# A change to a kernel

A Trainium2 kernel in raw Bass. Each change is traced through the code before it is run; then its result is given, and at the end why.

## The inputs

From the reference program:

~~~python
kernel_name = 'mk_seq_postln_d2_jaxref_r8_4c3368'
~~~

The reference program's inputs, by name, type and shape:

~~~text
L0_attn_x: float32 [4, 1024, 128]
L0_attn_w_qkv: float32 [8, 16, 48]
L0_attn_w_proj: float32 [8, 16, 16]
L0_attn_b_proj: float32 [128]
L0_ffn_W_router: float32 [128, 8]
L0_ffn_b_router: float32 [8]
L0_ffn_W1: float32 [8, 128, 512]
L0_ffn_b1: float32 [8, 512]
L0_ffn_W2: float32 [8, 512, 128]
L0_ffn_b2: float32 [8, 128]
L1_attn_a: float32 [128]
L1_attn_b: float32 [128]
L1_attn_out_w: float32 [128, 128]
L1_attn_out_b: float32 [128]
L1_attn_n1_w: float32 [128]
L1_attn_n2_w: float32 [128]
L1_attn_w1_w: float32 [512, 128]
L1_attn_w1_b: float32 [512]
L1_attn_w2_w: float32 [512, 128]
L1_attn_w2_b: float32 [512]
L1_attn_w3_w: float32 [128, 512]
L1_attn_w3_b: float32 [128]
L1_ffn_wqkv: float32 [2, 128, 1536]
L1_ffn_q_scale: float32 [2, 64]
L1_ffn_k_scale: float32 [2, 64]
L1_ffn_wo: float32 [2, 512, 128]
L1_ffn_ln_g: float32 [2, 128]
L1_ffn_ln_b: float32 [2, 128]
L1_ffn_w1: float32 [2, 128, 682]
L1_ffn_b1: float32 [2, 682]
L1_ffn_w2: float32 [2, 341, 128]
L1_ffn_b2: float32 [2, 128]
~~~

## The kernel

This version passes the check below. Parts that the changes do not touch are left out, as marked.

~~~python
from contextlib import ExitStack
import numpy as np
import concourse.bass as bass
from concourse import mybir
ALU = mybir.AluOpType
ACT = mybir.ActivationFunctionType
AX = mybir.AxisListType
F32 = mybir.dt.float32
BF16 = mybir.dt.bfloat16
U32 = mybir.dt.uint32
P = 128
B, N, C = 4, 1024, 128
T = B * N
NT = T // P
NS = T // 512
TB = N // P
H0, D0, G0 = 16, 8, 8
HG = 4
NG = B * H0 // HG
# ... lines 20 to 23 left out
NE, FE = 8, 512
HE = FE // P
HID1 = 512
H1 = HID1 // P
# ... lines 28 to 35 left out
EPS = 1e-5
class Chain:
    def __init__(self, eng, sem, settled):
        self.settled = settled
        self.eng, self.sem, self.base, self.n, self.done = eng, sem, 0, 0, 0
    def loop(self, turn, per):
        self.done += self.n
        self.base, self.n, self.per = self.done + turn * per, 0, per
    def close(self, turns):
        assert self.n == self.per, (self.n, self.per)
        self.done += turns * self.per
        self.base, self.n = self.done, 0
    def link(self, ins, settle=False):
        self.n += 1
        ins.then_inc(self.sem, 1)
        self.eng.wait_ge(self.sem, self.base + self.n)
        if settle:
            self.settle()
    def settle(self):
        self.eng.nop().then_inc(self.settled, 1)
# ... lines 56 to 65 left out
def network_kernel(nc, d, out):
    ctx = ExitStack()
    with ctx:
# ... lines 69 to 72 left out
        def sb(name, shape, dt=F32, at=ctx):
            return at.enter_context(nc.sbuf_tensor(name, shape, dt))
        PS = ctx.enter_context(nc.psum_tensor("PS", [P, 8, 512], F32))
        parts_dram = nc.dram_tensor("parts_dram", [2, 3, B * P, N], BF16, kind="Internal").ap()
        max_dram = nc.dram_tensor("max_dram", [NBUF, 3, HG * N], BF16, kind="Internal").ap()
        x_tm = sb("x_tm", [P, NT, C])
        ident = sb("ident", [P, P])
        identb = sb("identb", [P, P], BF16)
        o_all = sb("o_all", [P, NG, 2, HG, HG * D0])
        neghalf = sb("neghalf", [P, 8])
# ... lines 83 to 89 left out
        cols1 = sb("cols1", [P, 4])
        a_tanh = sb("a_tanh", [P, 1])
# ... lines 92 to 94 left out
        at = ExitStack()
# ... lines 96 to 105 left out
        pre = ExitStack()
        xcm = sb("xcm", [P, T], at=pre)
        qk32 = sb("qk32", [P, 2, 2, N], at=pre)
        parts = sb("parts", [P, 2, 2, 3, N], BF16, at=pre)
        res = sb("res", [P, N], at=pre)
        pre.close()
        probs = sb("probs", [P, 2, HG, N], at=at)
        at.close()
        rt = ExitStack()
        x_cm = sb("x_cm", [P, T], at=rt)
        w_all = sb("w_all", [P, NT, NE], at=rt)
        w1s = sb("w1s", [P, NE, FE], at=rt)
        w2s = sb("w2s", [P, NE, HE, C], at=rt)
        hid = sb("hid", [P, 2, HE, 512], at=rt)
        pj = ExitStack()
        ost = sb("ost", [P, 2, 4, C], at=pj)
        ocm = sb("ocm", [P, 2, 512], at=pj)
        y1 = sb("y1", [P, 2, 4, C], at=pj)
        xs = sb("xs", [P, 2, 4, C], at=pj)
        xc = sb("xc", [P, 2, 512], at=pj)
        st6 = sb("st6", [P, 2, 4, 6], at=pj)
        mv = sb("mv", [P, 2, 4, 2], at=pj)
        rstd = sb("rstd", [P, 2, 4], at=pj)
        lg = sb("lg", [P, 2, 4, NE], at=pj)
        v8 = sb("v8", [P, 2, 4, 8], at=pj)
        ix8 = sb("ix8", [P, 2, 4, 8], U32, at=pj)
        ixf = sb("ixf", [P, 2, 4, 2], at=pj)
        gap = sb("gap", [P, 2, 4], at=pj)
        e2 = sb("e2", [P, 2, 4], at=pj)
        wpair = sb("wpair", [P, 2, 3, 4], at=pj)
        hot = sb("hot", [P, 2, 2, 4, NE], at=pj)
# ... lines 137 to 165 stand in the diff
        n_all = o_all[:].rearrange("p g a t c -> p (g a t c)")
        wl = sb("wl", [P, L2, 3 * INNER], at=lo)
        wo = sb("wo", [P, L2, PAIRS, C], at=lo)
        ff1 = sb("ff1", [P, L2, 2, HF * P], at=lo)
        ff2 = sb("ff2", [P, L2, HF, C], at=lo)
        ffb1 = sb("ffb1", [P, L2, 2, HF], at=lo)
        ffb2 = sb("ffb2", [P, L2, C], at=lo)
# ... lines 173 to 177 left out
        yl = sb("yl", [P, 2, 4, C], at=lo)
        xl = sb("xl", [P, 2, 4, C], at=lo)
# ... lines 180 to 205 left out
        (const_ready, blocks_zeroed, weights_loaded, x_loaded) = \
            sems("const_ready blocks_zeroed weights_loaded x_loaded")
# ... lines 208 to 214 left out
        (ost_ready, oT_done, ocm_ready, proj_done, sum_ready, var_ready, rstd_ready, x1_ready, x1T_done) = \
            sems("ost_ready oT_done ocm_ready proj_done sum_ready var_ready rstd_ready x1_ready x1T_done")
        (xc_ready, route_done, gap_ready, e2_ready, wts_ready, wT_done, wT_ready, b2_done, acc_ready) = \
            sems("xc_ready route_done gap_ready e2_ready wts_ready wT_done wT_ready b2_done acc_ready")
        (cm_ready, experts_loaded, out_stored) = \
            sems("cm_ready experts_loaded out_stored")
# ... lines 221 to 223 left out
        (up_done, relu_done, down_done, moe_added) = \
            sems("up_done relu_done down_done moe_added")
        (mid_loaded, yin_ready, var2_ready, rstd2_ready, xr_ready, xrT_done, u_ready, scanned, ssm_done) = \
            sems("mid_loaded yin_ready var2_ready rstd2_ready xr_ready xrT_done u_ready scanned ssm_done")
        (x3_done, xrT2_done, xn_ready, z_ready, tanh_ready) = \
# ... lines 229 to 245 left out
        parts_stored = [[sem(f"parts_stored{b}_{w}") for w in "qk"] for b in range(B)]
# ... lines 247 to 249 left out
        RING, VALUES = 5, 3
        BODY_USES = len(ring_uses(True, True, True))
        NFULL = NG - 4
        WEIGHTS = 16 * (2 * G0 + 7)
# ... lines 254 to 273 left out
        def norm_stats(dve, ch, src, st, mvx, h, ready, square=None):
            for t in range(4):
                ins = dve.bn_stats(st[:, h, t, :], src[:, t, :])
            ch.link(ins, settle=True)
            for t in range(4):
                ins = dve.bn_aggr(mvx[:, h, t, :], st[:, h, t, :])
            if square is not None:
                ch.link(ins)
                ch.link(dve.tensor_tensor(square[:, h, :], mvx[:, h, :, 0], mvx[:, h, :, 0], ALU.mult))
                ins = dve.tensor_tensor(mvx[:, h, :, 1], mvx[:, h, :, 1], square[:, h, :], ALU.add)
            ins.then_inc(ready, 1)
        def rstds(pool, ch, pairs, base, ready, done, mvx, r):
            def pair(i):
                ch.loop(i, 2)
                for h in range(2):
                    pool.wait_ge(ready, base + i * 2 + h + 1)
                    ch.settle()
                    ch.link(pool.tensor_scalar(r[:, h, :], mvx[:, h, :, 1], EPS, None, ALU.add))
                    pool.tensor_tensor(r[:, h, :], r[:, h, :], neghalf[:, 0:4], ALU.pow).then_inc(done, 1)
            with pool.Fori(0, pairs) as i:
                pair(i)
            ch.close(pairs)
        def turn4(pe, bank, src, done):
            for t in range(4):
                mm = pe.transpose(PS[:, bank, t * P:(t + 1) * P], src(t), ident[:])
            mm.then_inc(done, 1)
        def four(bank):
            return PS[:, bank, :].rearrange("p (t c) -> p t c", t=4)
        def every4(row):
# ... lines 303 to 308 stand in the diff
                tile(b, 1, None if last else (b + 1, 0))
            with eng.Fori(0, B - 1) as b:
                if ch is not None:
                    ch.loop(b, 2 * per)
                both(b, False)
            if ch is not None:
                ch.close(B - 1)
            both(B - 1, True)
        NORMED = 3
        def tile_steps(eng, step, ch=None, per=0):
            for i in range(4):
                step(i, i, True, i >= 1, i >= 2)
            with eng.Fori(0, NT // 4 - 2) as it:
                if ch is not None:
                    ch.loop(it, 4 * per)
# ... lines 324 to 329 left out
        def settle(eng):
            eng.nop().then_inc(act_settled, 1)
        def wait(eng, what, value):
            if not isinstance(value, int) or value > 0:
                eng.wait_ge(what, value)
        block = ctx.enter_context(nc.Block())
        @block.sync
        def _(sp):
            for b in range(B):
                sp.dma_start(xcm[:, b * N:(b + 1) * N], d["x_cm"][:, b * N:(b + 1) * N]).then_inc(xcm_loaded[b], 16)
                if b == 0:
                    sp.wait_ge(blocks_zeroed, 2)
                    for g in range(G0):
                        c = C // G0
                        sp.dma_start(wq_bd[g * c:(g + 1) * c, 3 * g * c:3 * (g + 1) * c], d["w_qkv"][g])\
                          .then_inc(weights_loaded, 16)
                        sp.dma_start(wp_bd[g * c:(g + 1) * c, g * c:(g + 1) * c], d["w_proj"][g])\
                          .then_inc(weights_loaded, 16)
            sp.dma_start(x_tm[:], d["x_tm"]).then_inc(x_loaded, 16)
            sp.dma_start(bp_row[:], d["b_proj"].partition_broadcast(P)).then_inc(weights_loaded, 16)
            sp.dma_start(wr[:], d["w_router"]).then_inc(weights_loaded, 16)
            sp.dma_start(br_row[:], d["b_router"].partition_broadcast(P)).then_inc(weights_loaded, 16)
            sp.dma_start(b2s[:], d["moe_b2"]).then_inc(weights_loaded, 16)
            sp.dma_start(b1c[:], d["moe_b1"]).then_inc(weights_loaded, 16)
            sp.dma_start(cols1[:], d["cols1"]).then_inc(weights_loaded, 16)
            sp.dma_start(iota8[:], d["iota8"].partition_broadcast(P)).then_inc(weights_loaded, 16)
            for b in range(B):
                for w in range(2):
                    sp.wait_ge(split, 8 * b + 4 * w + 4)
                    sp.dma_start(parts_dram[w, :, b * P:(b + 1) * P, :].rearrange("s r t -> r s t"),
                                 parts[:, b % 2, w, :, :]).then_inc(parts_stored[b][w], 16)
            for stored in parts_stored:
                for one in stored:
                    sp.wait_ge(one, 16)
            sp.wait_ge(rows_filled, 3)
            def load_stack(g, u):
                for i in range(3):
                    for j in range(3):
                        r = (3 * i + j) * D0
                        for dst, w, part in ((qst, 0, i), (kst, 1, j)):
                            src = parts_dram[w, part, bass.ds(g * (HG * D0), HG * D0), :]\
                                .rearrange("(h d) t -> d h t", d=D0)
                            sp.dma_start(dst[r:r + D0, u, :, :], src).then_inc(stack_loaded[u], 16)
            def turn_max(it, u, used):
                sp.wait_ge(ring_used, used)
                sp.dma_start(max_dram[u].rearrange("s (r t) -> (s r) t", t=P), mT[:]).then_inc(max_stored, 16)
                sp.wait_ge(max_stored, 16 * (it * NBUF + u) + 16)
                sp.dma_start(qst[ZROWS:SROWS, u, :, :], max_dram[u].rearrange("s (h t) -> s h t", h=HG))\
# ... lines 378 to 381 left out
            def body(it, u, used, phase, nxt, aft):
                if aft:
                    it2, u2 = later(it, u, 2)
                    sp.wait_ge(st_ready, (it * NBUF + u) * (2 * HG * TB) + 1)
                    load_stack(it2 * NBUF + u2, u2)
                if nxt:
                    it1, u1 = later(it, u, 1)
                    turn_max(it1, u1, used + 32 + 16 * aft + 1)
            attention_bodies(sp, body)
            sp.wait_ge(out_norm, 2 * NG + 1)
# ... lines 392 to 398 stand in the diff
                sp.dma_start(dst, src).then_inc(mid_loaded, 16)
            sp.wait_ge(z_added, NS + 1)
            for dst, src in ((wl[:], d["wqkv"]), (wo[:], d["wo"]), (ff1[:], d["ff1"]), (ff2[:], d["ff2"]), (ffb1[:], d["ffb1"]),
                             (ffb2[:], d["ffb2"].partition_broadcast(P)), (lgb[:], d["lgb"]), (mask[:], d["mask"]),
                             (rot[:], d["rot"]), (qks[:], d["qks"].partition_broadcast(P))):
                sp.dma_start(dst, src).then_inc(late_loaded, 16)
            sp.wait_ge(kept, LNS + NS)
            sp.dma_start(out, x_tm[:]).then_inc(out_stored, 16)
            sp.wait_ge(out_stored, 16)
        @block.gpsimd
        def _(pool):
# ... lines 410 to 416 left out
            pool.memset(neghalf[:], -0.5).then_inc(const_ready, 1)
# ... lines 418 to 420 left out
                                   pattern=[[-1, P]], channel_multiplier=1).then_inc(const_ready, 1)
            ch.link(pool.memset(vaug[:], 0.0))
            ch.link(pool.memset(vaug[:, :, :, :, D0:D0 + 1], 1.0))
            pool.nop().then_inc(vaug_filled, 1)
            ch.link(pool.memset(qst[64:ZROWS, :, :, :].bitcast(F32), 0.0))
            pool.nop().then_inc(rows_filled, 1)
# ... lines 427 to 443 stand in the diff
            pool.nop().then_inc(late_filled, 1)
            for l in range(L2):
                def step(i, r, proj, scores, output):
                    n, u = l * NT + i, r % 2
                    if proj:
                        pool.wait_ge(qpart_ready, n + 1)
                        wait(pool, qT_done, n)
                        pool.tensor_tensor(qkr[:, 0, :], prod[:, 0, 0, :], prod[:, 0, 1, :], ALU.add).then_inc(q_rot, 1)
                        pool.wait_ge(kpart_ready, n + 1)
                        ch.link(pool.tensor_tensor(ksum[:], prod[:, 1, 0, :], prod[:, 1, 1, :], ALU.add))
                        pool.wait_ge(ssq_ready, 2 * n + 1)
                        ch.settle()
# ... lines 456 to 468 left out
                        pool.tensor_tensor(rqk[:, u, 0, :], rin[:, 0, :],
                                           neghalf[:, 0:1].broadcast_to([P, H2]), ALU.pow).then_inc(rqk_ready, 1)
# ... lines 471 to 474 left out
        def _(act):
# ... lines 476 to 501 left out
            act.wait_ge(split, 8 * B)
# ... lines 503 to 518 left out
            def prepare(k, b, h):
                n = b * 2 + h
                if k == 0:
                    act.wait_ge(oT_done, n + 1)
                    act.activation(ocm[:, h, :], PS[:, TURNS, :], ACT.Copy).then_inc(ocm_ready, 1)
                if k == 2:
                    act.wait_ge(x1T_done, n + 1)
                    act.activation(xc[:, h, :], PS[:, TURNS, :], ACT.Copy).then_inc(xc_ready, 1)
                    act.activation(x_cm[:, bass.ds(b * N + h * 512, 512)], PS[:, TURNS, :], ACT.Copy)\
                       .then_inc(cm_ready, 1)
                if k == 3:
                    act.wait_ge(gap_ready, n + 1)
                    act.activation(e2[:, h, :], gap[:, h, :], ACT.Exp).then_inc(e2_ready, 1)
                if k == 4:
                    act.wait_ge(wT_done, n + 1)
                    act.activation(wT[:, h, :], PS[0:NE, TURNS, :], ACT.Copy).then_inc(wT_ready, 1)
# ... lines 535 to 541 stand in the diff
                    for t in range(HE):
# ... lines 543 to 561 stand in the diff
                    act.wait_ge(gate_done, i * H1 + t + 1)
                    act.activation(sg[:, t % 2, :], PS[:, t % 2, :], ACT.Silu, bias=gu_b[:, 1, t:t + 1])\
                       .then_inc(silu_done, 1)
            act.wait_ge(z_added, NS + 1)
            def to_shifted(b, h, base):
                act.wait_ge(xlT_done, base + b * 2 + h + 1 + 1)
                settle(act)
                act.activation(h_all[0:64, b, h * 512:h * 512 + 512], PS[0:64, 4 * h, :], ACT.Copy)
                act.activation(h_all[64:P, b, h * 512 + 1:h * 512 + 513], PS[64:P, 4 * h, :], ACT.Copy)\
                   .then_inc(h_ready, 1)
            with act.Fori(0, B) as b:
                for h in range(2):
                    act.wait_ge(xlT_done, b * 2 + 1)
                    settle(act)
# ... lines 576 to 580 left out
            def keep_tile(i, u):
                at = (i % TB) * P
                act.activation(hs[:, u, :], h_all[:, i // TB, bass.ds(at, P)], ACT.Copy).then_inc(hs_ready, 1)
            for l in range(L2):
                act.wait_ge(h_ready, (l + 1) * NS + 1)
                def step(i, r, proj, scores, output):
# ... lines 587 to 595 left out
                    if proj:
                        wait(act, ssq_ready, 2 * n)
                        for k, done in enumerate((qp_done, kp_done)):
                            act.wait_ge(done, n + 1)
# ... lines 600 to 602 left out
                        act.activation(vring[:, r, :], PS[:, 2, :], ACT.Copy).then_inc(v_kept, 1)
# ... lines 604 to 648 left out
        def _(pe):
# ... lines 650 to 653 left out
            for b in range(B):
                pe.wait_ge(xcm_loaded[b], 16)
                for w, (done, evac) in enumerate(((q_done, q_evac), (k_done, k_evac))):
                    if b:
                        pe.wait_ge(evac, b)
                    for t in range(2):
                        mm = pe.matmul(PS[:, 2 * w + t, :], wq_bd[:, w * C:(w + 1) * C],
# ... lines 661 to 664 left out
                for t in range(TB):
                    mm = pe.matmul(PS[:, 4 + t // 4, (t % 4) * P:(t % 4 + 1) * P],
# ... lines 667 to 676 left out
            def max_unit(it, u, i):
# ... lines 678 to 680 left out
                bank = ring_slot()
# ... lines 682 to 684 left out
            def max_turn(it, u):
                pe.wait_ge(maxsplit, (it * NBUF + u) * 5 + 5)
                bank = ring_slot()
# ... lines 688 to 698 left out
            def value_unit(it, u, kt, half):
# ... lines 700 to 705 left out
                for h in range(HG):
                    mm = pe.matmul(PS[32 * h:32 * h + 32, VALUES + half, :], vaug[:, u, kt, h, :],
# ... lines 708 to 710 left out
            def out_turn(it, u, half):
                pe.wait_ge(o_evac, (it * NBUF + u) * 2 + half + 1 + 1)
                bank = ring_slot()
                for t in range(4):
                    mm = pe.transpose(PS[:, bank, t * P:(t + 1) * P],
# ... lines 716 to 746 left out
            def prepare(k, b, h):
                n = b * 2 + h
                if k == 0:
                    pe.wait_ge(ost_ready, n + 1)
                    turn4(pe, TURNS, lambda t: ost[:, h, t, :], oT_done)
                if k == 1:
                    pe.wait_ge(ocm_ready, n + 1)
                    wait(pe, acc_ready, n)
                    for t in range(4):
                        mm = pe.matmul(PS[:, PRODUCTS, t * P:(t + 1) * P], ocm[:, h, t * P:(t + 1) * P],
                                       wp_bd[:], start=True, stop=True)
                    mm.then_inc(proj_done, 1)
                if k == 2:
                    pe.wait_ge(x1_ready, n + 1)
                    turn4(pe, TURNS, lambda t: xs[:, h, t, :], x1T_done)
                if k == 3:
                    pe.wait_ge(xc_ready, n + 1)
                    for t in range(4):
                        mm = pe.matmul(PS[:, PRODUCTS, t * NE:(t + 1) * NE], xc[:, h, t * P:(t + 1) * P],
                                       wr[:], start=True, stop=True)
                    mm.then_inc(route_done, 1)
                if k == 4:
                    pe.wait_ge(wts_ready, n + 1)
                    pe.wait_ge(cm_ready, n + 1)
                    for t in range(4):
                        mm = pe.transpose(PS[0:NE, TURNS, t * P:(t + 1) * P], wts[:, h, t, :], ident[:])
                    mm.then_inc(wT_done, 1)
                if k == 5:
                    pe.wait_ge(wT_ready, n + 1)
                    for t in range(4):
                        mm = pe.matmul(PS[:, PRODUCTS, t * P:(t + 1) * P], wT[:, h, t * P:(t + 1) * P],
                                       b2s[:], start=True, stop=True)
                    mm.then_inc(b2_done, 1)
            pe.wait_ge(out_norm, 2 * NG + 1)
            for k in range(STEPS):
# ... lines 782 to 789 stand in the diff
                        pe.matmul(PS[:, t, :], w1s[:, e, t * P:(t + 1) * P], x_cm[:, bass.ds(i * 512, 512)],
                                  start=True, stop=True).then_inc(up_done, 1)
                def down(e):
                    m = i * NE + e
                    pe.wait_ge(relu_done, m * HE + 2 * HE)
                    pe.wait_ge(moe_added, m + 1)
                    for t in range(4):
                        for k in range(HE):
                            mm = pe.matmul(PS[:, 4 + e % 2, t * P:(t + 1) * P], hid[:, e % 2, k, t * P:(t + 1) * P],
                                           w2s[:, e, k, :], start=(k == 0), stop=(k == HE - 1))
                    mm.then_inc(down_done, 1)
                up(0)
# ... lines 802 to 828 stand in the diff
                for t in range(H1):
                    pe.wait_ge(gate_done, i * H1 + t + 1)
                    for w, done, bank in ((wg, g_done, 0), (wu, u_done, 2)):
                        pe.matmul(PS[:, bank + t % 2, :], w[:, t * P:(t + 1) * P], x_n[:, bass.ds(i * 512, 512)],
                                  start=True, stop=True).then_inc(done, 1)
                pe.wait_ge(gate_done, i * H1 + H1 + 2)
                wait(pe, z_added, i + 1)
                for t in range(4):
                    for k in range(H1):
                        mm = pe.matmul(PS[:, 4, t * P:(t + 1) * P], hm[:, k, t * P:(t + 1) * P], w3[:, k, :],
                                       start=(k == 0), stop=(k == H1 - 1))
                mm.then_inc(mlp_done, 1)
            pe.wait_ge(late_loaded, 16 * 10)
            def turned_inputs(src, ready, base):
                with pe.Fori(0, B) as b:
                    for h in range(2):
                        pe.wait_ge(ready, base + b * 2 + h + 1)
# ... lines 846 to 848 left out
            pe.wait_ge(h_ready, NS + 1)
            for l in range(L2):
                def step(i, r, proj, scores, output):
# ... lines 852 to 860 left out
                    if proj:
                        pe.wait_ge(hs_ready, n + 1)
                        for k, (done, free) in enumerate(((qp_done, qpart_ready), (kp_done, kpart_ready),
# ... lines 864 to 867 left out
                            pe.matmul(PS[:, k, :], hs[:, u, :], wl[:, l, k * INNER:(k + 1) * INNER],
                                      start=True, stop=True).then_inc(done, 1)
                    def half_scores(c):
# ... lines 871 to 873 left out
                        for h in range(4 * c, 4 * c + 4):
                            to = PS[:, 3 + h % 4 // 2, (h % 2) * 192:(h % 2) * 192 + 192]
                            pe.matmul(to, identb[:], mask[:, (i - 1) % TB, :], start=True, stop=False)
                            mm = pe.matmul(to, qz[:, h // 2, h % 2, :], kwin[:, w, h // 2, 64:256],
                                           start=False, stop=True)
                        mm.then_inc(sc_done, 1)
# ... lines 880 to 892 left out
                    def values(c):
# ... lines 894 to 897 left out
                        for chunk in range(2):
                            v = vring[:, (r + 1 + chunk) % 4, :]
                            for k in range(2):
                                h = 2 * c + k
                                mm = pe.matmul(PS[64 * k:64 * k + 64, 7, c * P:(c + 1) * P], v[:, h * DH:(h + 1) * DH],
# ... lines 903 to 918 left out
                    if output:
                        pe.wait_ge(oTs_ready, m + 1)
                        for c in range(PAIRS):
                            mm = pe.matmul(PS[:, 7, 0:C], oT[:, c, :], wo[:, l, c, :], start=(c == 0),
# ... lines 923 to 939 left out
                def forward(b, h, after):
# ... lines 941 to 954 left out
                    for t in range(4):
                        for k in range(HF):
                            mm = pe.matmul(PS[:, 4, t * P:(t + 1) * P], hf[:, k, t * P:(t + 1) * P], ff2[:, l, k, :],
# ... lines 958 to 966 left out
        def _(dve):
# ... lines 968 to 1018 left out
            def body(it, u, used, phase, nxt, aft):
# ... lines 1020 to 1024 left out
                for n, (what, i) in enumerate(ring_uses(nxt, aft, True)):
                    bank = ring_bank(phase + n)
# ... lines 1027 to 1049 left out
            def prepare(k, b, h):
                n = b * 2 + h
                if k == 0:
                    src = o_all[:, bass.ds(b * HG, HG), h, :, :].rearrange("p g t c -> p t g c")
                    dve.tensor_scalar(ost[:, h, :, :].rearrange("p t (g c) -> p t g c", g=HG), src, 1.0, None,
                                      ALU.mult).then_inc(ost_ready, 1)
                if k == 1:
# ... lines 1057 to 1065 left out
                    ins.then_inc(var_ready, 1)
                    dve.wait_ge(rstd_ready, n + 1)
# ... lines 1068 to 1071 left out
                if k == 3:
# ... lines 1073 to 1078 left out
                    dve.tensor_tensor(gap[:, h, :], v8[:, h, :, 1], v8[:, h, :, 0], ALU.subtract).then_inc(gap_ready, 1)
# ... lines 1080 to 1087 left out
                    for j in range(2):
                        ins = dve.tensor_tensor(hot[:, h, j, :, :], iota8[:].unsqueeze(1).broadcast_to([P, 4, NE]),
                                                ixf[:, h, :, j:j + 1].broadcast_to([P, 4, NE]), ALU.is_equal)
                    ch.link(ins)
                    for j in range(2):
                        ins = dve.tensor_tensor(hot[:, h, j, :, :], hot[:, h, j, :, :],
                                                wpair[:, h, j, :].unsqueeze(2).broadcast_to([P, 4, NE]), ALU.mult)
                    ch.link(ins)
                    ch.link(dve.tensor_tensor(wts[:, h, :, :], hot[:, h, 0, :, :], hot[:, h, 1, :, :], ALU.add))
                    dve.tensor_copy(w_all[:, bass.ds(b * TB + h * 4, 4), :], wts[:, h, :, :]).then_inc(wts_ready, 1)
                if k == 5:
                    dve.wait_ge(b2_done, n + 1)
                    dve.tensor_tensor(x_tm[:, bass.ds(b * TB + h * 4, 4), :], four(PRODUCTS), xs[:, h, :, :], ALU.add)\
                       .then_inc(acc_ready, 1)
            PREP_LINKS = 3 + 4 + 6
# ... lines 1103 to 1113 stand in the diff
                    dve.wait_ge(moe_added, m + 2)
                    for t in range(4):
                        x = x_tm[:, i * 4 + t, :]
                        ins = dve.scalar_tensor_tensor(out=x, in0=PS[:, 4 + e % 2, t * P:(t + 1) * P],
# ... lines 1118 to 1172 stand in the diff
                    dve.wait_ge(u_done, i * H1 + t + 1)
                    dve.wait_ge(silu_done, i * H1 + t + 1)
                    dve.wait_ge(mlp_done, i + 1)
                    dve.scalar_tensor_tensor(out=hm[:, t, :], in0=PS[:, 2 + t % 2, :], scalar=gu_b[:, 0, t:t + 1],
                                             in1=sg[:, t % 2, :], op0=ALU.add, op1=ALU.mult).then_inc(gate_done, 1)
                dve.wait_ge(mlp_done, i + 2)
                x = x_tm[:, bass.ds(i * 4, 4), :]
                dve.tensor_tensor(x, four(4), x, ALU.add).then_inc(z_added, 1)
            dve.wait_ge(z_added, NS + 1)
            ch.link(dve.memset(h_all[64:P, :, 0:1], 0.0))
            with dve.Fori(0, B) as b:
                ch.loop(b, 2)
# ... lines 1185 to 1202 left out
            for l in range(L2):
# ... lines 1204 to 1211 left out
                def step(i, r, proj, scores, output):
                    n, u = l * NT + i, r % 2
                    j, m, w = n - 1, n - 2, 1 - u
                    def parts(k, ready, rotated):
# ... lines 1216 to 1225 left out
                        ins.then_inc(ready, 1)
                    def squares(k):
                        dve.tensor_reduce(ssq[:, u, k, :], sqb[:, k, :].rearrange("p (h c) -> p h c", h=H2),
                                          AX.X, ALU.add).then_inc(ssq_ready, 1)
# ... lines 1230 to 1354 left out
    return mask, np.ascontiguousarray(rot.astype(f)), np.arange(NE, dtype=f)
# ... lines 1356 to 1408 left out
~~~

## The check

Each version is built for the chip and then run in the instruction-level simulator with its race detector on. The run must end, and the outputs must be finite and agree with the reference within bounds. A version can fail by a data race, a semaphore race, a deadlock, NaN or inf, wrong values, a read of memory that it has not written, or a refusal by the build. The simulator fills memory that was never written with NaN and refuses most reads of bytes that still belong to an earlier tile.

## Change 1, to the kernel above

~~~diff
--- before.py
+++ after.py
@@ -137,29 +137,27 @@
         wts = sb("wts", [P, 2, 4, NE], at=pj)
         wT = sb("wT", [NE, 2, 512], at=pj)
         pj.close()
+        x_n = o_all[:].rearrange("p g a t c -> p (g a t c)")
+        ow = sb("ow", [P, C], at=rt)
+        ob_row = sb("ob_row", [P, C], at=rt)
+        w3b_row = sb("w3b_row", [P, C], at=rt)
+        wu = sb("wu", [P, HID1], at=rt)
+        wg = sb("wg", [P, HID1], at=rt)
+        w3 = sb("w3", [P, H1, C], at=rt)
+        gu_b = sb("gu_b", [P, 2, H1], at=rt)
+        yin = sb("yin", [P, 2, 4, C], at=rt)
+        x2 = sb("x2", [P, 2, 4, C], at=rt)
+        x3 = sb("x3", [P, 2, 4, C], at=rt)
+        xr = sb("xr", [P, 2, 4, C], at=rt)
+        st6d = sb("st6d", [P, 2, 4, 6], at=rt)
+        mvd = sb("mvd", [P, 2, 4, 2], at=rt)
+        sqd = sb("sqd", [P, 2, 4], at=rt)
+        rsd = sb("rsd", [P, 2, 4], at=rt)
+        u_cm = sb("u_cm", [P, N], at=rt)
+        y_cm = sb("y_cm", [P, N], at=rt)
+        sg = sb("sg", [P, 2, 512], at=rt)
+        hm = sb("hm", [P, H1, 512], at=rt)
         rt.close()
-        dd = ExitStack()
-        x_n = sb("x_n", [P, T], at=dd)
-        ow = sb("ow", [P, C], at=dd)
-        ob_row = sb("ob_row", [P, C], at=dd)
-        w3b_row = sb("w3b_row", [P, C], at=dd)
-        wu = sb("wu", [P, HID1], at=dd)
-        wg = sb("wg", [P, HID1], at=dd)
-        w3 = sb("w3", [P, H1, C], at=dd)
-        gu_b = sb("gu_b", [P, 2, H1], at=dd)
-        yin = sb("yin", [P, 2, 4, C], at=dd)
-        x2 = sb("x2", [P, 2, 4, C], at=dd)
-        x3 = sb("x3", [P, 2, 4, C], at=dd)
-        xr = sb("xr", [P, 2, 4, C], at=dd)
-        st6d = sb("st6d", [P, 2, 4, 6], at=dd)
-        mvd = sb("mvd", [P, 2, 4, 2], at=dd)
-        sqd = sb("sqd", [P, 2, 4], at=dd)
-        rsd = sb("rsd", [P, 2, 4], at=dd)
-        u_cm = sb("u_cm", [P, N], at=dd)
-        y_cm = sb("y_cm", [P, N], at=dd)
-        sg = sb("sg", [P, 2, 512], at=dd)
-        hm = sb("hm", [P, H1, 512], at=dd)
-        dd.close()
         lo = ExitStack()
         x5 = sb("x5", [P, NT, C], at=lo)
         h_all = sb("h_all", [P, B, N + 1], at=lo)
@@ -303,6 +301,18 @@
             return row.unsqueeze(1).broadcast_to([P, 4, C])
         STEPS, TURNS, PRODUCTS = 6, 6, 7
         STEP_AFTER = {0: 0, 1: 1, 3: 2, 4: 3, 6: 4, 7: 5}
+        def expert_tiles(eng, tile, ch=None, per=0):
+            def both(b, before, last):
+                tile(b, 0, (b, 1), before)
+                tile(b, 1, None if last else (b + 1, 0), before)
+            both(0, None, False)
+            with eng.Fori(0, B - 2) as it:
+                if ch is not None:
+                    ch.loop(it, per)
+                both(it + 1, it, False)
+            if ch is not None:
+                ch.close(B - 2)
+            both(B - 1, B - 2, True)
         def wide_tiles(eng, tile, ch=None, per=0):
             def both(b, last):
                 tile(b, 0, (b, 1))
@@ -392,7 +402,6 @@
             for e in range(NE):
                 sp.dma_start(w1s[:, e, :], d["moe_w1"][:, e, :]).then_inc(experts_loaded, 16)
                 sp.dma_start(w2s[:, e, :, :], d["moe_w2"][:, e, :, :]).then_inc(experts_loaded, 16)
-            sp.wait_ge(moe_added, NS * NE + 2)
             for dst, src in ((ow[:], d["out_w"]), (ob_row[:], d["out_b"].partition_broadcast(P)),
                              (w3b_row[:], d["w3_b"].partition_broadcast(P)), (wu[:], d["w1_w"]), (wg[:], d["w2_w"]),
                              (w3[:], d["w3_w"]), (gu_b[:], d["gu_b"])):
@@ -427,17 +436,25 @@
             ch.link(pool.memset(kst[64:ZROWS, :, :, :].bitcast(F32), 0.0))
             pool.nop().then_inc(rows_filled, 1)
             pool.memset(kst[ZROWS:SROWS, :, :, :], 1.0).then_inc(rows_filled, 1)
-            PERB = 2
-            with pool.Fori(0, B) as b:
-                ch.loop(b, PERB)
-                for h in range(2):
-                    pool.wait_ge(var_ready, b * 2 + h + 1)
-                    ch.settle()
-                    ch.link(pool.tensor_scalar(rstd[:, h, :], mv[:, h, :, 1], EPS, None, ALU.add))
-                    pool.tensor_tensor(rstd[:, h, :], rstd[:, h, :], neghalf[:, 0:4], ALU.pow)\
-                        .then_inc(rstd_ready, 1)
-            ch.close(B)
-            rstds(pool, ch, 3 * B, 0, var2_ready, rstd2_ready, mvd, rsd)
+            def rstd_of(ready, done, count, mvx, r, h):
+                pool.wait_ge(ready, count)
+                ch.settle()
+                ch.link(pool.tensor_scalar(r[:, h, :], mvx[:, h, :, 1], EPS, None, ALU.add))
+                pool.tensor_tensor(r[:, h, :], r[:, h, :], neghalf[:, 0:4], ALU.pow).then_inc(done, 1)
+            def ssm_rstds(b, norms):
+                for k in norms:
+                    for h in range(2):
+                        rstd_of(var2_ready, rstd2_ready, b * 6 + 2 * k + h + 1, mvd, rsd, h)
+            def beside_experts(b, h, after, before):
+                if before is not None and h == 0:
+                    ssm_rstds(before, (0, 1))
+                if after is not None:
+                    rstd_of(var_ready, rstd_ready, after[0] * 2 + after[1] + 1, mv, rstd, after[1])
+                if before is not None and h == 0:
+                    ssm_rstds(before, (2,))
+            rstd_of(var_ready, rstd_ready, 1, mv, rstd, 0)
+            expert_tiles(pool, beside_experts, ch, 2 + 6)
+            ssm_rstds(B - 1, (0, 1, 2))
             rstds(pool, ch, B, 0, var3_ready, rstd3_ready, mvl, rsl)
             for t in (qz, kwin, pbuf, vring):
                 ch.link(pool.memset(t[:], 0.0))
@@ -535,7 +552,16 @@
             for k in range(STEPS):
                 prepare(k, 0, 0)
             act.nop().then_inc(relu_done, HE)
-            def experts(b, h, after):
+            act.wait_ge(weights_loaded, WEIGHTS)
+            act.activation(a_tanh[:], cols1[:, 0:1], ACT.Tanh).then_inc(tanh_ready, 1)
+            def ssm_input(b):
+                act.wait_ge(moe_added, (b + 1) * (2 * NE) + 2)
+                for h in range(2):
+                    act.wait_ge(z_ready, b * 2 + 1)
+                    settle(act)
+                    act.activation(yin[:, h, :, :], x_tm[:, bass.ds(b * TB + h * 4, 4), :], ACT.Copy)\
+                       .then_inc(yin_ready, 1)
+            def experts(b, h, after, before):
                 for e in range(NE):
                     m = (b * 2 + h) * NE + e
                     act.wait_ge(down_done, m + 1)
@@ -543,19 +569,14 @@
                         act.wait_ge(up_done, m * HE + t + 1)
                         act.activation(hid[:, e % 2, t, :], PS[:, t, :], ACT.Relu,
                                        bias=b1c[:, e * HE + t:e * HE + t + 1]).then_inc(relu_done, 1)
+                    if e == 0 and h == 0 and before is not None:
+                        ssm_input(before)
                     if after is not None and e - 1 in STEP_AFTER:
                         prepare(STEP_AFTER[e - 1], *after)
                 if after is not None:
                     prepare(STEP_AFTER[NE - 1], *after)
-            wide_tiles(act, experts)
-            act.wait_ge(moe_added, NS * NE + 2)
-            act.activation(a_tanh[:], cols1[:, 0:1], ACT.Tanh).then_inc(tanh_ready, 1)
-            with act.Fori(0, B) as b:
-                for h in range(2):
-                    act.wait_ge(z_ready, b * 2 + 1)
-                    settle(act)
-                    act.activation(yin[:, h, :, :], x_tm[:, bass.ds(b * TB + h * 4, 4), :], ACT.Copy)\
-                       .then_inc(yin_ready, 1)
+            expert_tiles(act, experts)
+            ssm_input(B - 1)
             with act.Fori(0, NS) as i:
                 for t in range(H1):
                     act.wait_ge(g_done, i * H1 + t + 1)
@@ -782,8 +803,44 @@
                 prepare(k, 0, 0)
             pe.nop().then_inc(down_done, 2)
             pe.wait_ge(experts_loaded, 16 * 2 * NE)
-            def experts(b, h, after):
+            pe.wait_ge(mid_loaded, 16 * 7)
+            def ssm(k, b):
+                for h in range(2):
+                    bank = TURNS + h
+                    if k == 0:
+                        pe.wait_ge(xr_ready, b * 4 + h + 1)
+                        turn4(pe, bank, lambda t: xr[:, h, t, :], xrT_done)
+                    if k == 1:
+                        pe.wait_ge(scanned, b + 1)
+                        for t in range(4):
+                            mm = pe.matmul(PS[:, bank, t * P:(t + 1) * P],
+                                           y_cm[:, h * 512 + t * P:h * 512 + (t + 1) * P], ow[:], start=True, stop=True)
+                        mm.then_inc(ssm_done, 1)
+                    if k == 2:
+                        pe.wait_ge(xr_ready, b * 4 + 2 + h + 1)
+                        turn4(pe, bank, lambda t: xr[:, h, t, :], xrT2_done)
+            def experts(b, h, after, before):
                 i = b * 2 + h
+                def between(slot):
+                    n = None if after is None else after[0] * 2 + after[1]
+                    if before is not None and slot == 2:
+                        pe.wait_ge(acc_ready, i + 1)
+                        if n is not None:
+                            pe.wait_ge(var_ready, n + 1)
+                        ssm(0 if h == 0 else 2, before)
+                    if before is not None and slot == 5 and h == 0:
+                        pe.wait_ge(cm_ready, n + 1)
+                        pe.wait_ge(gap_ready, n + 1)
+                        ssm(1, before)
+                    if after is not None and slot in STEP_AFTER:
+                        if before is not None and slot == 3:
+                            if h == 0:
+                                pe.wait_ge(scanned, before + 1)
+                            else:
+                                pe.wait_ge(xn_ready, before * 2 + 2)
+                        if before is not None and slot == 6 and h == 0:
+                            pe.wait_ge(var2_ready, before * 6 + 6)
+                        prepare(STEP_AFTER[slot], *after)
                 def up(e):
                     for t in range(HE):
                         pe.wait_ge(relu_done, (i * NE + e) * HE + t + 1)
@@ -802,27 +859,13 @@
                 for e in range(1, NE):
                     up(e)
                     down(e - 1)
-                    if after is not None and e - 1 in STEP_AFTER:
-                        prepare(STEP_AFTER[e - 1], *after)
+                    between(e - 1)
                 down(NE - 1)
-                if after is not None:
-                    prepare(STEP_AFTER[NE - 1], *after)
-            wide_tiles(pe, experts)
-            pe.wait_ge(mid_loaded, 16 * 7)
-            with pe.Fori(0, B) as b:
-                for h in range(2):
-                    pe.wait_ge(xr_ready, b * 4 + h + 1)
-                    turn4(pe, 4 * h, lambda t: xr[:, h, t, :], xrT_done)
-                pe.wait_ge(scanned, b + 1)
-                for h in range(2):
-                    for t in range(4):
-                        mm = pe.matmul(PS[:, 4 * h + 1, t * P:(t + 1) * P], y_cm[:, h * 512 + t * P:h * 512 + (t + 1) * P],
-                                       ow[:], start=True, stop=True)
-                    mm.then_inc(ssm_done, 1)
-                for h in range(2):
-                    pe.wait_ge(xr_ready, b * 4 + 2 + h + 1)
-                    turn4(pe, 4 * h + 2, lambda t: xr[:, h, t, :], xrT2_done)
-                pe.wait_ge(xn_ready, b * 2 + 2)
+                between(NE - 1)
+            expert_tiles(pe, experts)
+            for k in range(3):
+                ssm(k, B - 1)
+            pe.wait_ge(xn_ready, NS)
             pe.wait_ge(z_ready, NS + 1)
             pe.nop().then_inc(mlp_done, 1)
             with pe.Fori(0, NS) as i:
@@ -1103,11 +1146,62 @@
             for k in range(STEPS):
                 prepare(k, 0, 0)
             dve.nop().then_inc(moe_added, 2)
-            def experts(b, h, after):
+            dve.wait_ge(mid_loaded, 16 * 7)
+            dve.wait_ge(tanh_ready, 1)
+            SSM_LINKS = 23
+            def ssm(k, b):
+                if k == 0:
+                    dve.wait_ge(z_ready, b * 2 + 1)
+                    for h in range(2):
+                        dve.wait_ge(yin_ready, b * 2 + h + 1)
+                        norm_stats(dve, ch, yin[:, h, :, :], st6d, mvd, h, var2_ready)
+                    for h in range(2):
+                        dve.wait_ge(rstd2_ready, b * 6 + h + 1)
+                        for t in range(4):
+                            ins = dve.tensor_scalar(x2[:, h, t, :], yin[:, h, t, :], mvd[:, h, t, 0:1],
+                                                    rsd[:, h, t:t + 1], ALU.subtract, ALU.mult)
+                        ch.link(ins)
+                        norm_stats(dve, ch, x2[:, h, :, :], st6d, mvd, h, var2_ready, sqd)
+                    for h in range(2):
+                        dve.wait_ge(rstd2_ready, b * 6 + 2 + h + 1)
+                        for t in range(4):
+                            ins = dve.tensor_scalar(xr[:, h, t, :], x2[:, h, t, :], rsd[:, h, t:t + 1], None, ALU.mult)
+                        ins.then_inc(xr_ready, 1)
+                if k == 1:
+                    for h in range(2):
+                        dve.wait_ge(xrT_done, b * 2 + h + 1)
+                        ins = dve.tensor_scalar(u_cm[:, h * 512:h * 512 + 512], PS[:, TURNS + h, :], cols1[:, 2:3], cols1[:, 1:2],
+                                                ALU.mult, ALU.mult)
+                    ch.link(ins)
+                    dve.tensor_tensor_scan(y_cm[:], a_tanh[:].broadcast_to([P, N]), u_cm[:], 0.0, ALU.mult, ALU.add)\
+                       .then_inc(scanned, 1)
+                if k == 2:
+                    for h in range(2):
+                        dve.wait_ge(ssm_done, b * 2 + h + 1)
+                        ch.link(dve.tensor_tensor(x3[:, h, :, :], four(TURNS + h), x2[:, h, :, :], ALU.add))
+                        ch.link(dve.tensor_tensor(x3[:, h, :, :], x3[:, h, :, :], every4(ob_row[:]), ALU.add))
+                        norm_stats(dve, ch, x3[:, h, :, :], st6d, mvd, h, var2_ready, sqd)
+                    for h in range(2):
+                        dve.wait_ge(rstd2_ready, b * 6 + 4 + h + 1)
+                        for t in range(4):
+                            ins = dve.tensor_scalar(xr[:, h, t, :], x3[:, h, t, :], rsd[:, h, t:t + 1], None, ALU.mult)
+                        ins.then_inc(xr_ready, 1)
+                    for h in range(2):
+                        ch.link(dve.tensor_tensor(x2[:, h, :, :], x2[:, h, :, :], x3[:, h, :, :], ALU.add))
+                        dve.tensor_tensor(x_tm[:, bass.ds(b * TB + h * 4, 4), :], x2[:, h, :, :], every4(w3b_row[:]), ALU.add)\
+                           .then_inc(z_ready, 1)
+                if k == 3:
+                    for h in range(2):
+                        dve.wait_ge(xrT2_done, b * 2 + h + 1)
+                        dve.tensor_scalar(x_n[:, bass.ds(b * N + h * 512, 512)], PS[:, TURNS + h, :], cols1[:, 3:4], None,
+                                          ALU.mult).then_inc(xn_ready, 1)
+            def experts(b, h, after, before):
                 i = b * 2 + h
                 dve.wait_ge(acc_ready, i + 1)
                 if after is not None:
                     prepare(0, *after)
+                if before is not None and h == 0:
+                    ssm(0, before)
                 for e in range(NE):
                     m = i * NE + e
                     dve.wait_ge(down_done, m + 3)
@@ -1118,55 +1212,16 @@
                                                        scalar=w_all[:, i * 4 + t, e:e + 1], in1=x,
                                                        op0=ALU.mult, op1=ALU.add)
                     ins.then_inc(moe_added, 1)
+                    if before is not None and e in (2, 5):
+                        if h == 0:
+                            ssm(1 if e == 2 else 2, before)
+                        elif e == 2:
+                            ssm(3, before)
                     if after is not None and e and e in STEP_AFTER:
                         prepare(STEP_AFTER[e], *after)
-            wide_tiles(dve, experts, ch, PREP_LINKS)
-            dve.wait_ge(mid_loaded, 16 * 7)
-            dve.wait_ge(tanh_ready, 1)
-            with dve.Fori(0, B) as b:
-                ch.loop(b, 23)
-                for h in range(2):
-                    dve.wait_ge(yin_ready, b * 2 + h + 1)
-                    norm_stats(dve, ch, yin[:, h, :, :], st6d, mvd, h, var2_ready)
-                for h in range(2):
-                    dve.wait_ge(rstd2_ready, b * 6 + h + 1)
-                    for t in range(4):
-                        ins = dve.tensor_scalar(x2[:, h, t, :], yin[:, h, t, :], mvd[:, h, t, 0:1],
-                                                rsd[:, h, t:t + 1], ALU.subtract, ALU.mult)
-                    ch.link(ins)
-                    norm_stats(dve, ch, x2[:, h, :, :], st6d, mvd, h, var2_ready, sqd)
-                for h in range(2):
-                    dve.wait_ge(rstd2_ready, b * 6 + 2 + h + 1)
-                    for t in range(4):
-                        ins = dve.tensor_scalar(xr[:, h, t, :], x2[:, h, t, :], rsd[:, h, t:t + 1], None, ALU.mult)
-                    ins.then_inc(xr_ready, 1)
-                for h in range(2):
-                    dve.wait_ge(xrT_done, b * 2 + h + 1)
-                    ins = dve.tensor_scalar(u_cm[:, h * 512:h * 512 + 512], PS[:, 4 * h, :], cols1[:, 2:3], cols1[:, 1:2],
-                                            ALU.mult, ALU.mult)
-                ch.link(ins)
-                dve.tensor_tensor_scan(y_cm[:], a_tanh[:].broadcast_to([P, N]), u_cm[:], 0.0, ALU.mult, ALU.add)\
-                   .then_inc(scanned, 1)
-                for h in range(2):
-                    dve.wait_ge(ssm_done, b * 2 + h + 1)
-                    ch.link(dve.tensor_tensor(x3[:, h, :, :], four(4 * h + 1), x2[:, h, :, :], ALU.add))
-                    ch.link(dve.tensor_tensor(x3[:, h, :, :], x3[:, h, :, :], every4(ob_row[:]), ALU.add))
-                    norm_stats(dve, ch, x3[:, h, :, :], st6d, mvd, h, var2_ready, sqd)
-                for h in range(2):
-                    dve.wait_ge(rstd2_ready, b * 6 + 4 + h + 1)
-                    for t in range(4):
-                        ins = dve.tensor_scalar(xr[:, h, t, :], x3[:, h, t, :], rsd[:, h, t:t + 1], None, ALU.mult)
-                    ins.then_inc(xr_ready, 1)
-                for h in range(2):
-                    ch.link(dve.tensor_tensor(x2[:, h, :, :], x2[:, h, :, :], x3[:, h, :, :], ALU.add))
-                    dve.tensor_tensor(x_tm[:, bass.ds(b * TB + h * 4, 4), :], x2[:, h, :, :], every4(w3b_row[:]), ALU.add)\
-                       .then_inc(z_ready, 1)
-                for h in range(2):
-                    dve.wait_ge(xrT2_done, b * 2 + h + 1)
-                    dve.tensor_scalar(x_n[:, bass.ds(b * N + h * 512, 512)], PS[:, 4 * h + 2, :], cols1[:, 3:4], None,
-                                      ALU.mult).then_inc(xn_ready, 1)
-                dve.wait_ge(z_ready, b * 2 + 2 + 1)
-            ch.close(B)
+            expert_tiles(dve, experts, ch, 2 * PREP_LINKS + SSM_LINKS)
+            for k in range(4):
+                ssm(k, B - 1)
             dve.nop().then_inc(gate_done, 2)
             with dve.Fori(0, NS) as i:
                 for t in range(H1):
~~~

### Trace

1. Inventory, in diff order.
   - Allocation: `x_n` becomes a view of `o_all`. The `dd` buffers, `ow` through `hm`, move to stack `rt`. They are allocated after `pj.close()` and before `rt.close()`.
   - New helper `expert_tiles`, with argument `before`.
   - SP: `sp.wait_ge(moe_added, NS * NE + 2)` is removed before the seven `mid_loaded` DMAs.
   - Pool: rstd work for `mv/rstd` and `mvd/rsd` is interleaved.
   - ACT: `a_tanh` and `yin` are produced beside the experts.
   - PE: `ssm` uses banks 6 and 7 between expert slots, with new waits.
   - DVE: `ssm` is split into k = 0..3 and called inside `experts`; the chain count is 2*13+23.

2. Does `x_n` over `o_all` destroy unread data? Per partition `o_all` holds 16*2*4*32 = 4096 floats, the same as T. `prepare(0, b, h)` reads groups 4b..4b+3, floats 1024b..1024b+1023. `ssm(3, b)` writes `b * N + h * 512`, the same batch's floats. Batch 0 of `x_n` is written in tile (1,1), while the reads of batch 0 came in tiles (0,0) and (0,1), and ACT and PE consumed `ost`, not `o_all`. Later reads touch batch 2 floats. The view closes cleanly.

3. Where do the moved buffers lie? `sb` enters `nc.sbuf_tensor` on a given stack, and closing a stack frees its space; `pre.close()` followed by `probs` uses exactly that. Within `rt` come `x_cm`, `w_all`, `w1s`, `w2s`, `hid`, then the `pj` tensors, then `pj.close()`. Taking the first byte after `hid` as 0, the `pj` bytes per partition are:
   - `ost` 2*4*128*4 = 4096: 0 to 4096
   - `ocm` 2*512*4 = 4096: 4096 to 8192
   - `y1`: 8192 to 12288
   - `xs`: 12288 to 16384
   - `xc`: 16384 to 20480, then the small ones.

   The moved buffers start at the same 0:
   - `ow` 0 to 512, `ob_row` to 1024, `w3b_row` to 1536
   - `wu` to 3584, `wg` to 5632, `w3` to 7680, `gu_b` to 7712
   - `yin` 7712 to 11808, `x2` 11808 to 15904, and so on.

   So `ow`, `ob_row`, `w3b_row`, `wu` and part of `wg` lie on `ost`. The rest of `wg`, plus `w3` and `gu_b`, lie on `ocm`. `yin` lies on `ocm` and `y1`, and `x2` on `y1` and `xs`. In the earlier version these regions were also shared in address space, but the removed SP wait kept them apart in time.

4. Does anything now order the mid loads after `prepare`? SP runs `sp.wait_ge(out_norm, 2 * NG + 1)`, then the sixteen `experts_loaded` DMAs, then directly the seven `sp.dma_start(dst, src).then_inc(mid_loaded, 16)`. Lines 392 to 398 are all in the diff, so no wait hides between. On the other side, DVE runs `prepare(k, 0, 0)`, whose k = 0 writes `ost[:, 0, :, :]`, bytes 0 to 2048, with `.then_inc(ost_ready, 1)`. PE reads it in `turn4(pe, TURNS, lambda t: ost[:, h, t, :], oT_done)`, and ACT then writes `ocm[:, 0, :]`, bytes 4096 to 6144. SP waits on none of `ost_ready`, `oT_done`, `ocm_ready` or `proj_done` before the DMAs. `ow[:]` is written by DMA at bytes 0 to 512 with no order against DVE's write or PE's read. `wg` and `w3` cross `ocm` in the same way.

5. Could the order exist in the other direction? DVE has `dve.wait_ge(mid_loaded, 16 * 7)` only after the `prepare(k, 0, 0)` loop and after `dve.nop().then_inc(moe_added, 2)`. PE's wait likewise follows its loop. Neither wait covers the first preparation. The DMA queue does not help: issue on SP gives no order against DVE or PE, and the Trainium skill's DMA engine page leaves ordering to a completion semaphore. The pair is unordered, and it is a write against a write and a read.

6. What follows afterwards, if the first conflict were overlooked? In tile (0,0), `prepare(0, 0, 1)` writes `ost[:, 1, :, :]`, bytes 2048 to 4096, over `wu` and `wg` already loaded. `prepare(0, 1, 0)` in tile (0,1) writes bytes 0 to 2048 over `ow`, `ob_row` and `w3b_row`. On a chip `ssm(1, 0)` on PE would then multiply by `ost` data. Also ACT writes `yin` for batch 0 in tile (1,0) while `prepare` for tile (1,1) uses `ocm` and `y1`. On a chip values would be wrong as well.

7. Is there a deadlock that would come first? DVE's `mid_loaded` and `tanh_ready` waits need only DMAs and ACT after `weights_loaded`; both arrive. For tile (1,0), before = 0, ACT waits `moe_added` >= 1*16+2 = 18, met once the sixteenth expert step ends. DVE then needs `yin_ready` 1, which ACT gives after e = 0 relus; PE's `up(0)` there needs only earlier relus. Pool's order is norms 0 and 1, then `var_ready`, then norm 2. DVE's is `ssm(0)`, `prepare(1)` after e = 1, `ssm(2)` after e = 5. They match. PE `ssm(1)` in slot 5 needs `scanned` 1, from DVE e = 2. Slot 6 waits `var2_ready` 6, from `ssm(2)`, which needs `ssm_done` from slot 5. In tile (1,1), slot 2 does `ssm(2)` and DVE e = 2 does `ssm(3)`; slot 3 waits `xn_ready` 2. No cycle shows. In the last tile `after` is None, and `n` is used without a None test only for h = 0, where it is set.

8. Chain counts. `ssm` k = 0: 2 plain stats links, then 2*(1+3) = 8. k = 1: 1. k = 2: 2*(2+3) = 10 plus 2. The sum is 23, as `SSM_LINKS`. Pool: two links from `var_ready` norms and six from ssm norms, 8. `close(B - 2)` agrees with two loop turns. No assertion fires.

9. Space: `rt` holds about 65 KiB plus about 44 KiB of moved buffers, with 32 KiB of `x_tm` and `o_all` below and a few small constants. That is well under 208 KiB in the printed parts. The left-out lines 83 to 89 and 92 to 94 hold more, but the printed uses there are small matrices and rows. No refusal is evident.

10. Weighing. The fault met first is the mid loads into the bytes of `ost` and `ocm` while the first preparation uses them, unordered on every schedule. The reads of overwritten `ow` and `wu` come later. With the race detector on, the forecast is a data race.

Verdict before the run: it fails with a data race (chance of passing: 4 in 100).

### Result

The version failed with a data race.

~~~text
RaceCondition: Single-core race (core 0)
WRITE(ow) without proper synchronization with prior op READ(ost) which is PE instruction #3265, but this WRITE is only synchronized with PE instructions through #3264. The current op is SDMA packets on HWDGE queue of SP (qSPDynamicHW) engines 0,1,2,3,4,5,6,7,8,9,10,11,12,13,14,15 (#372 on engine 0).
Prior Instruction I-8484 :  PE Matmult wait:S[ost_ready]>=1 out=[dt.float32@PS_set+3072:[[4096, 128], [1, 128]]] in=[dt.float32@ident_set:[[128, 128], [1, 128]], dt.float32@ost_set:[[1024, 128], [1, 128]]] start_tensor_calc=True stop_tensor_calc=True is_transpose=True tile_size=(128, 128) tile_position=(0, 0) 
Current Instruction I-411 :  SP DMACopy out=[dt.float32@ow_set:[[128, 128], [1, 128]]] in=[dt.float32@in_out_w_set:[[128, 128], [1, 128]]] queue=qSPDynamicHW mode=Copy oob_is_err=True cce_op=AluOpType.bypass single_packet=False ant_dge_precooked=True  update:S[mid_loaded]+=16
~~~

## Trying a fix

Step 4 found it: SP's `mid_loaded` DMA writes `ow` over `ost` while PE instruction #3265, the `ost_ready`-gated transpose, may still read it. Step 6's later overwrites share the cause, so both buffer groups need separate bytes; a wait on the first preparation alone would not suffice.

~~~diff
--- before.py
+++ after.py
@@ -118,5 +118,5 @@
         w2s = sb("w2s", [P, NE, HE, C], at=rt)
         hid = sb("hid", [P, 2, HE, 512], at=rt)
-        pj = ExitStack()
+        pj = rt
         ost = sb("ost", [P, 2, 4, C], at=pj)
         ocm = sb("ocm", [P, 2, 512], at=pj)
@@ -137,5 +137,4 @@
         wts = sb("wts", [P, 2, 4, NE], at=pj)
         wT = sb("wT", [NE, 2, 512], at=pj)
-        pj.close()
         x_n = o_all[:].rearrange("p g a t c -> p (g a t c)")
         ow = sb("ow", [P, C], at=rt)
~~~

With `pj` naming `rt` and no early close, `ow` through `hm` follow `wT`, so neither loads nor `yin` touch preparation bytes, and one stack still closes in order. `rt` grows to about 135 KiB; with `x_tm` and `o_all` about 167 KiB, which likely fits beside the constants. The loads now reach higher bytes of the attention buffers, ordered by `out_norm`. A hidden fault in the new PSUM interleaving remains possible, but the recounted waits match. Chance of passing: 84 in 100.

The patched version passed the check.

The pass confirms, in the simulator, that separate bytes clear the race and that no second fault showed; the patched version was not run on a chip. The patch cures the fault and adds no order. It gives up the reuse of the 26 KiB of preparation buffers and keeps the whole interleaving; no other printed place needs mending. Its space estimate and its reading of the attention buffers rested partly on left-out lines.

## Why change 1 failed

The rule, from the message and the code: a write into reused bytes must be ordered after the earlier reads and writes of them; for a DMA against another engine's use, that takes a wait. In the kernel before the change, `ow` lay in `dd`, over finished `rt` buffers, and the removed `moe_added` wait stood before its load.

A chip would be harmed. `ow` is loaded once, before `pe.wait_ge(mid_loaded, 16 * 7)`, and `prepare(0, 1, 0)` then overwrites it before `ssm(1, 0)` reads it (from the code, not run).

The trace in hindsight. The forecast of the trace was right. Steps 3 to 5 decided it: the overlay, then the missing wait.

Step 3 is false in "these regions were also shared". Counted from the start of `rt`, the old `dd` ended at 61280 bytes and `ost` began at 66560. The old `ow`, at 16384, lay on `w_all`.

Step 2 is false in "the reads of batch 0 came in tiles (0,0) and (0,1)". They came in the preparation before the tiles and in tile (0,0); tile (0,1) reads batch 1. It is also false that ACT consumed `ost`: only PE reads `ost`, and ACT copies PE's result from PSUM into `ocm`. Its conclusion holds.

The sums 23 and 8 in step 8 recount correctly. The second fault, step 6's overwritten `ow` and `wu`, is absent from the patched version. Its pass also settles, for the simulator, step 7's doubt about a cycle. It settles space as well, and for a larger `rt` than the one step 9 counted, which rested partly on left-out lines.

To carry over. When buffers move to an outer stack but are allocated after an inner stack closes, add up which inner bytes they take, and check that each write into them is ordered after the inner uses that come before it, and that no inner write lands on them while their data is still to be read.
